# Causal rotary attention, then a feed-forward layer with routed low-rank experts

A Trainium2 kernel in raw Bass, and a series of changes to it. Each change is traced through the code, then its result is given.

The kernel takes 2048 tokens in four chunks of 512. For each chunk the jobs named in PROJECT and FINISH, S and W aside, form a product on the tensor engine, mostly in the PSUM bank pm, which the vector engine consumes in take; job_full and job_fed hand the bank back and forth. Rotated keys and queries are split into three bfloat16 parts, which DMAs from the sync engine stack into kpair and qst. 272 score units rotate through the three slots of ps; the scalar engine exponentiates them into pbuf, GpSimd masks the diagonal ones, and values accumulates in po until evacuate copies it to oT. A bound per chunk decides whether row maxima are also computed and subtracted, and hand-placed semaphores order everything.

## The inputs

The reference program's inputs, by name, type and shape:

~~~text
L0_attn_x: float32 [1, 2048, 128]
L0_attn_w_qkv: float32 [128, 384]
L0_attn_w_out: float32 [128, 128]
L0_ffn_base_W: float32 [128, 128]
L0_ffn_base_b: float32 [128]
L0_ffn_shared_A: float32 [16, 128]
L0_ffn_shared_B: float32 [128, 16]
L0_ffn_routed_A: float32 [6, 16, 128]
L0_ffn_routed_B: float32 [6, 128, 16]
L0_ffn_router_W: float32 [6, 128]
L0_ffn_router_b: float32 [6]
~~~

## The kernel

This version passes the check below.

~~~python
from contextlib import ExitStack
import concourse.bass as bass
import numpy as np
from concourse import mybir
F32 = mybir.dt.float32
BF16 = mybir.dt.bfloat16
I32 = mybir.dt.int32
ALU = mybir.AluOpType
ACT = mybir.ActivationFunctionType
AX = mybir.AxisListType
P = 128
S = 2048
D = 128
H = 16
DH = D // H
NP = H // 2
CH = 512
NC = S // CH
TC = CH // P
NT = S // P
GH = 4
NG = H // GH
E, R = 6, 16
RD = R + E * R
SCALE = DH ** -0.5
EPS = 1e-5
BOUND = 60.0
MASKED = -3.0e38
ONE_ONE = float(np.array([0x3F803F80], np.uint32).view(np.float32)[0])
SLOTS = ((0, 0), (0, 1), (1, 0), (1, 1), (0, 2), (2, 0))
SHIFT = 2 * DH * len(SLOTS)
SHIFT_ROWS = 3
ROWS = SHIFT + 2 * SHIFT_ROWS
NS = 3
NPB = 7
LAG = 5
def plan():
    units, blocks = [], []
    for c in range(NC):
        for g in range(NG):
            work = [("full", kt) for kt in range(4 * c + 1)] + [("ends", 4 * c + 1), ("mid", 4 * c + 2)]
            for n, (kind, kt) in enumerate(work):
                diagonal = kt >= 4 * c
                mine = []
                for pair in ((0, 1),) if kind == "mid" else ((0,), (1,)):
                    mine.append(len(units))
                    units.append(dict(c=c, g=g, kind=kind, kt=kt, pairs=pair, diagonal=diagonal, block=len(blocks)))
                blocks.append(dict(c=c, g=g, kind=kind, kt=kt, units=mine, first=n == 0,
                                   last=n == len(work) - 1, diagonal=diagonal))
    return units, blocks
UNITS, BLOCKS = plan()
MASKS_THROUGH = [sum(u["diagonal"] for u in UNITS[:n + 1]) for n in range(len(UNITS))]
FIRST_UNIT = [next(n for n, u in enumerate(UNITS) if u["c"] == c) for c in range(NC)]
def pieces(unit_kind):
    return {"full": [(0, 0, CH, 0)],
            "ends": [(0, P, CH - P, 0), (2, CH - P, P, CH - P)],
            "mid": [(0, 2 * P, 2 * P, 0)]}[unit_kind]
PROJECT = ("T", "K", "KS", "Q", "QS", "V", "B", "S")
NO_PRODUCT = ("S", "W")
FINISH = ("N0", "N1", "A", "O", "X", "R", "W", "U", "F")
ROOM = {"T": 1.2, "K": 1.4, "KS": 4.5, "Q": 1.4, "QS": 5.0, "V": 1.6, "B": 1.0, "S": 7.0,
        "N0": 1.6, "N1": 1.6, "A": 1.4, "O": 5.5, "X": 1.4, "R": 4.0, "W": 5.0, "U": 1.4, "F": 6.0}
def schedule():
    jobs = [(name, 0) for name in PROJECT[:-1]] + [("T", 1), ("S", 0), ("K", 1)]
    first, at = len(jobs), {}
    for c in range(NC):
        begin = FIRST_UNIT[c]
        end = FIRST_UNIT[c + 1] if c + 1 < NC else len(UNITS)
        at_unit = begin + (LAG + 2 if c else 0)
        ahead = [(name, c + 1) for name in PROJECT[2 if c == 0 else 0:]] if c + 1 < NC else []
        behind = [(name, c - 1) for name in FINISH] if c else []
        spare = (end - begin) - 14 - sum(ROOM[name] for name, _ in ahead + behind)
        more = max(0.0, spare) / max(1, len(ahead + behind)) if c else 0.0
        for job in ahead + behind:
            at.setdefault(min(int(at_unit), end - 1), []).append(len(jobs))
            at_unit += ROOM[job[0]] + (more if job in behind else 0.0)
            jobs.append(job)
    tail = list(range(len(jobs), len(jobs) + len(FINISH)))
    jobs += [(name, NC - 1) for name in FINISH]
    return jobs, first, at, tail
JOBS, FIRST_JOBS, JOBS_AT, TAIL_JOBS = schedule()
JOB = {job: n for n, job in enumerate(JOBS)}
PRODUCTS = [sum(name not in NO_PRODUCT for name, _ in JOBS[:n + 1]) for n in range(len(JOBS))]
def build(nc, x, w_qkv, rope_c, rope_s, w_out, w_down, w_up, w_base, router_b, ident, head_sum,
          pick_sums, own_rows, lower, future, out):
    x_t = x.rearrange("(n p) d -> p n d", p=P)
    out_t = out.rearrange("(n p) d -> p n d", p=P)
    with ExitStack() as ctx:
        def sb(name, shape, dt=F32):
            return ctx.enter_context(nc.sbuf_tensor(name, shape, dt))
        def sem(name):
            return ctx.enter_context(nc.semaphore(name))
        wqkv = sb("wqkv", [P, 5, D])
        wout = sb("wout", [P, D])
        wdown = sb("wdown", [P, RD + E])
        wup = sb("wup", [RD + 1, D])
        wbase = sb("wbase", [P, D])
        rbias = sb("rbias", [P, E])
        idf = sb("idf", [P, P])
        idb = sb("idb", [P, P], BF16)
        hsum = sb("hsum", [P, H])
        pick = sb("pick", [P, GH * (DH + 1)])
        own = sb("own", [P, 2])
        low = sb("low", [P, E, E])
        fut = sb("fut", [P, P])
        futb = sb("futb", [P, P], BF16)
        cosT = sb("cosT", [P, 2, CH])
        sinT = sb("sinT", [P, 2, CH])
        xs = sb("xs", [P, NT, D])
        kst = sb("kst", [P, H, S], BF16)
        kpair = sb("kpair", [P, NP, CH], BF16)
        qst = sb("qst", [P, NP, S], BF16)
        va = sb("va", [P, NT, H, DH + 1])
        pbuf = sb("pbuf", [P, NPB, 2 * CH])
        oT = sb("oT", [P, 2, NG, CH])
        xn = sb("xn", [P, TC, D])
        xnT = sb("xnT", [P, CH])
        rot = sb("rot", [P, 2, CH])
        rest = sb("rest", [P, 2, CH])
        parts = sb("parts", [P, 2, 3, CH], BF16)
        stats = sb("stats", [P, TC, 6])
        mv = sb("mv", [P, TC, 2])
        var = sb("var", [P, TC])
        rstd = sb("rstd", [P, TC])
        sq = sb("sq", [P, TC])
        absmax = sb("absmax", [P, 2])
        kmax = sb("kmax", [P, 1])
        bnd = sb("bnd", [P, 1])
        bmax = sb("bmax", [1, 1])
        flag = sb("flag", [1, NC], I32)
        rec = sb("rec", [P, 2, H])
        att = sb("att", [P, TC, D])
        low_rank = sb("low_rank", [P, TC, P])
        lg = sb("lg", [P, TC, E])
        small = sb("small", [P, TC])
        chosen = sb("chosen", [P, TC])
        gate = sb("gate", [P, TC, E])
        above = sb("above", [P, TC, E, E])
        ties = sb("ties", [P, TC, E, E])
        rank = sb("rank", [P, TC, E])
        rmax = sb("rmax", [P, TC, H])
        mparts = sb("mparts", [P, TC, 2, SHIFT_ROWS, NP])
        mrest = sb("mrest", [P, TC, H])
        mbf = sb("mbf", [P, TC, H], BF16)
        mrow = sb("mrow", [2 * SHIFT_ROWS * NP, CH], BF16)
        ps = ctx.enter_context(nc.psum_tensor("ps", [P, NS, 2, CH], F32))
        po = ctx.enter_context(nc.psum_tensor("po", [P, CH], F32))
        pm = ctx.enter_context(nc.psum_tensor("pm", [P, CH], F32))
        def bank(n):
            name, c = JOBS[n]
            if c == 0 and name in ("K", "KS", "Q", "QS", "V"):
                at = ("K", "KS", "Q", "QS", "V").index(name)
                return ps[:, at // 2, at % 2, :]
            if n == TAIL_JOBS[1]:
                return ps[:, 0, 0, :]
            if n == TAIL_JOBS[-1]:
                return ps[:, 1, 0, :]
            return pm[:, :]
        def fed(n):
            if JOBS[n][1] == 0 and JOBS[n][0] in ("K", "KS", "Q", "QS", "V"):
                return 2
            if n == TAIL_JOBS[1]:
                return PRODUCTS[n - 1]
            return PRODUCTS[n]
        x_in = [sem(f"x_in{c}") for c in range(NC)]
        rope_in = [sem(f"rope_in{c}") for c in range(NC)]
        ident_in, qkv_in, const_in, ffn_in = sem("ident_in"), sem("qkv_in"), sem("const_in"), sem("ffn_in")
        zeroed = sem("zeroed")
        ones_set = sem("ones_set")
        vec = sem("vec")
        parts_ready = sem("parts_ready")
        keys_in = [sem(f"keys_in{c}") for c in range(NC)]
        queries_in = [sem(f"queries_in{c}") for c in range(NC)]
        keys_ready = sem("keys_ready")
        v_ready = sem("v_ready")
        flag_ready = sem("flag_ready")
        job_fed = sem("job_fed")
        job_full = sem("job_full")
        scores_ready = sem("scores_ready")
        exp_ready = sem("exp_ready")
        masked = sem("masked")
        block_done = sem("block_done")
        o_free = sem("o_free")
        logits_ready = sem("logits_ready")
        logits_exp = sem("logits_exp")
        y_ready = sem("y_ready")
        stored = sem("stored")
        max_scores = [sem(f"max_scores{c}") for c in range(NC)]
        max_taken = [sem(f"max_taken{c}") for c in range(NC)]
        max_vec = [sem(f"max_vec{c}") for c in range(NC)]
        max_rows = [sem(f"max_rows{c}") for c in range(NC)]
        max_stacked = [sem(f"max_stacked{c}") for c in range(NC)]
        block = ctx.enter_context(nc.Block())
        def at_flag(engine, c):
            engine.wait_ge(flag_ready, c + 1)
            return engine.value_load(flag[0:1, c:c + 1], min_val=0, max_val=1)
        @block.sync
        def _(sp):
            def load_chunk(c):
                cols = slice(c * CH, (c + 1) * CH)
                sp.dma_start(xs[:, c * TC:(c + 1) * TC, :], x_t[:, c * TC:(c + 1) * TC, :]).then_inc(x_in[c], 16)
                if c == 0:
                    sp.dma_start(idf[:, :], ident).then_inc(ident_in, 16)
                    sp.dma_start(wqkv[:, :, :], w_qkv).then_inc(qkv_in, 16)
                sp.dma_start(cosT[:, c % 2, :], rope_c[:, cols]).then_inc(rope_in[c], 16)
                sp.dma_start(sinT[:, c % 2, :], rope_s[:, cols]).then_inc(rope_in[c], 16)
            def stack(c):
                sp.wait_ge(parts_ready, 2 * c + 1)
                if c:
                    sp.wait_ge(keys_ready, c)
                for r, (part, _) in enumerate(SLOTS):
                    sp.dma_start(kpair[2 * r * DH:2 * (r + 1) * DH, :, :], parts[:, 0, part, :]).then_inc(keys_in[c], 16)
                sp.wait_ge(parts_ready, 2 * c + 2)
                for r, (_, part) in enumerate(SLOTS):
                    sp.dma_start(qst[2 * r * DH:2 * (r + 1) * DH, :, c * CH:(c + 1) * CH],
                                 parts[:, 1, part, :]).then_inc(queries_in[c], 16)
            def stack_maxima(c):
                with sp.If(at_flag(sp, c) > 0):
                    sp.wait_ge(max_rows[c], 1)
                    sp.dma_start(qst[SHIFT:SHIFT + 2 * SHIFT_ROWS, :, c * CH:(c + 1) * CH],
                                 mrow[:, :]).then_inc(max_stacked[c], 16)
                    sp.wait_ge(max_stacked[c], 16)
            def store(c):
                sp.wait_ge(y_ready, c + 1)
                sp.dma_start(out_t[:, c * TC:(c + 1) * TC, :], xs[:, c * TC:(c + 1) * TC, :]).then_inc(stored, 16)
            load_chunk(0)
            for dst, src in ((own, own_rows), (pick, pick_sums), (hsum, head_sum), (fut, future)):
                sp.dma_start(dst[:, :], src).then_inc(const_in, 16)
            sp.dma_start(low[:, :, :], lower).then_inc(const_in, 16)
            load_chunk(1)
            stack(0)
            for dst, src in ((wout, w_out), (wdown, w_down), (wup, w_up), (wbase, w_base), (rbias, router_b)):
                sp.dma_start(dst[:, :], src).then_inc(ffn_in, 16)
            stack_maxima(0)
            for c in range(1, NC):
                stack(c)
                if 2 <= c + 1 < NC:
                    load_chunk(c + 1)
                if c >= 2:
                    store(c - 2)
                stack_maxima(c)
            store(NC - 2)
            store(NC - 1)
            sp.wait_ge(stored, 16 * NC)
        @block.gpsimd
        def _(pool):
            nc.gpsimd.memset(qst[SHIFT:ROWS, :, :].bitcast(F32), 0.0).then_inc(zeroed, 1)
            for u, unit in enumerate(UNITS):
                if not unit["diagonal"]:
                    continue
                pool.wait_ge(exp_ready, u + 1)
                buf = pbuf[:, u % NPB, :]
                if unit["kind"] == "mid":
                    edges = [buf.rearrange("p (h q) -> p h q", h=4)[:, :, 0:P]]
                else:
                    heads = buf.rearrange("p (h q) -> p h q", h=2)
                    edges = [heads[:, :, place:place + P] for _, _, _, place in pieces(unit["kind"])]
                for edge in edges:
                    ins = nc.gpsimd.affine_select(out=edge, in_=edge, compare_op=ALU.is_ge, fill=0.0, base=0,
                                                  pattern=[[0, edge.shape[1]], [1, P]], channel_multiplier=-1)
                ins.then_inc(masked, 1)
        @block.scalar
        def _(act):
            for u, unit in enumerate(UNITS):
                act.wait_ge(scores_ready, u + 1)
                if u >= NPB:
                    act.wait_ge(block_done, UNITS[u - NPB]["block"] + 1)
                nc.scalar.activation(pbuf[:, u % NPB, :], ps[:, u % NS, :, :].rearrange("p b q -> p (b q)"),
                                     ACT.Exp, scale=SCALE).then_inc(exp_ready, 1)
                for n in JOBS_AT.get(u, ()):
                    if JOBS[n][0] == "R":
                        act.wait_ge(logits_ready, JOBS[n][1] + 1)
                        nc.scalar.activation(gate[:, :, :], lg[:, :, :], ACT.Exp).then_inc(logits_exp, 1)
            act.wait_ge(logits_ready, NC)
            nc.scalar.activation(gate[:, :, :], lg[:, :, :], ACT.Exp).then_inc(logits_exp, 1)
        @block.vector
        def _(dve):
            steps = [0]
            def then(ins):
                steps[0] += 1
                ins.then_inc(vec, 1)
                dve.wait_ge(vec, steps[0])
            def inverse_sqrt():
                then(nc.vector.tensor_scalar(var[:, :], mv[:, :, 1], EPS, None, ALU.add))
                then(nc.vector.tensor_scalar(rstd[:, :].bitcast(I32), var[:, :].bitcast(I32), -0.5, float(0x5F3759DF),
                                             ALU.mult, ALU.add))
                for _ in range(3):
                    then(nc.vector.tensor_tensor(sq[:, :], rstd[:, :], rstd[:, :], ALU.mult))
                    then(nc.vector.scalar_tensor_tensor(sq[:, :], sq[:, :], -0.5, var[:, :], ALU.mult, ALU.mult))
                    then(nc.vector.scalar_tensor_tensor(rstd[:, :], sq[:, :], 1.5, rstd[:, :], ALU.add, ALU.mult))
            def layernorm(src):
                for t in range(TC):
                    ins = nc.vector.bn_stats(stats[:, t, :], src(t))
                then(ins)
                for t in range(TC):
                    ins = nc.vector.bn_aggr(mv[:, t, :], stats[:, t, :])
                then(ins)
                inverse_sqrt()
                for t in range(TC):
                    ins = nc.vector.tensor_scalar(xn[:, t, :], src(t), mv[:, t, 0:1], rstd[:, t:t + 1],
                                                  ALU.subtract, ALU.mult)
                then(ins)
            def evacuate(block_index):
                b = BLOCKS[block_index]
                dve.wait_ge(block_done, block_index + 1)
                nc.vector.tensor_copy(oT[:, b["c"] % 2, b["g"], :], po[:, :]).then_inc(o_free, 1)
            def rotate(which, c, product, swapped):
                if not swapped:
                    dve.wait_ge(rope_in[c], 32)
                    then(nc.vector.tensor_tensor(rot[:, which, :], product, cosT[:, c % 2, :], ALU.mult))
                else:
                    then(nc.vector.tensor_tensor(rest[:, which, :], product, sinT[:, c % 2, :], ALU.mult))
                    then(nc.vector.tensor_tensor(rot[:, which, :], rot[:, which, :], rest[:, which, :], ALU.add))
            def split(which, c):
                if c:
                    dve.wait_ge(keys_in[c - 1], 16 * len(SLOTS))
                    dve.wait_ge(queries_in[c - 1], 16 * len(SLOTS))
                whole, left, part = rot[:, which, :], rest[:, which, :], parts[:, which, :, :]
                then(nc.vector.tensor_copy(part[:, 0, :], whole))
                then(nc.vector.tensor_tensor(left, whole, part[:, 0, :], ALU.subtract))
                then(nc.vector.tensor_copy(part[:, 1, :], left))
                nc.vector.tensor_tensor(part[:, 2, :], left, part[:, 1, :], ALU.subtract).then_inc(parts_ready, 1)
            def bound(c):
                then(nc.vector.tensor_reduce(absmax[:, :], rot[:, :, :], AX.X, ALU.max, apply_absolute_value=True))
                if c:
                    then(nc.vector.tensor_tensor(kmax[:, :], kmax[:, :], absmax[:, 0:1], ALU.max))
                else:
                    then(nc.vector.tensor_copy(kmax[:, :], absmax[:, 0:1]))
                then(nc.vector.tensor_tensor(bnd[:, :], absmax[:, 1:2], kmax[:, :], ALU.mult))
            def choose():
                shape = [P, TC, E, E]
                this, other = (gate[:, :, :].unsqueeze(3).broadcast_to(shape), gate[:, :, :].unsqueeze(2).broadcast_to(shape))
                per_token = small[:, :].unsqueeze(2).broadcast_to([P, TC, E])
                then(nc.vector.tensor_tensor(ties[:, :, :, :], other, this, ALU.is_equal))
                nc.vector.tensor_reduce(small[:, :], gate[:, :, :], AX.X, ALU.add)
                then(nc.vector.tensor_tensor(ties[:, :, :, :], ties[:, :, :, :],
                                             low[:, :, :].unsqueeze(1).broadcast_to(shape), ALU.mult))
                then(nc.vector.tensor_tensor(above[:, :, :, :], other, this, ALU.is_gt))
                then(nc.vector.tensor_tensor(above[:, :, :, :], above[:, :, :, :], ties[:, :, :, :], ALU.add))
                then(nc.vector.tensor_reduce(rank[:, :, :], above[:, :, :, :], AX.X, ALU.add))
                then(nc.vector.scalar_tensor_tensor(gate[:, :, :], rank[:, :, :], 1.5, gate[:, :, :], ALU.is_lt, ALU.mult))
                then(nc.vector.tensor_reduce(chosen[:, :], gate[:, :, :], AX.X, ALU.add))
                then(nc.vector.scalar_tensor_tensor(small[:, :], small[:, :], 1e-6, chosen[:, :], ALU.mult, ALU.add))
                then(nc.vector.reciprocal(small[:, :], small[:, :]))
                then(nc.vector.tensor_tensor(gate[:, :, :], gate[:, :, :], per_token, ALU.mult))
            def take(n):
                name, c = JOBS[n]
                if name not in NO_PRODUCT:
                    dve.wait_ge(job_full, PRODUCTS[n])
                tiles = slice(c * TC, (c + 1) * TC)
                product = bank(n)
                by_tile = product.rearrange("p (t d) -> p t d", t=TC)
                if name in ("T", "A", "X"):
                    then(nc.vector.tensor_copy(xnT[:, :], product))
                elif name in ("K", "KS", "Q", "QS"):
                    which = 0 if name[0] == "K" else 1
                    rotate(which, c, product, len(name) == 2)
                    if len(name) == 2:
                        split(which, c)
                    if name == "QS":
                        bound(c)
                elif name == "V":
                    nc.vector.tensor_copy(va[:, tiles, :, 0:DH],
                                          product.rearrange("p (t h d) -> p t h d", t=TC, h=H)).then_inc(v_ready, 1)
                    dve.wait_ge(v_ready, c + 1)
                elif name == "S":
                    dve.wait_ge(keys_in[c], 16 * len(SLOTS))
                    for e in range(2):
                        ins = nc.vector.tensor_scalar(kst[0:ROWS, e::2, c * CH:(c + 1) * CH], kpair[0:ROWS, :, :],
                                                      own[0:ROWS, e:e + 1], None, ALU.mult)
                    ins.then_inc(keys_ready, 1)
                elif name == "B":
                    then(nc.vector.tensor_reduce(bmax[:, :], product[0:1, 0:H], AX.X, ALU.max))
                    nc.vector.tensor_scalar(flag[0:1, c:c + 1], bmax[:, :], BOUND / SCALE, None,
                                            ALU.is_gt).then_inc(flag_ready, 1)
                elif name[0] == "N":
                    two = slice(2 * int(name[1]), 2 * int(name[1]) + 2)
                    heads = product[:, 0:2 * H * (DH + 1)].rearrange("p (t h d) -> p t h d", t=2, h=H)
                    then(nc.vector.reciprocal(rec[:, :, :], heads[:, :, :, DH]))
                    then(nc.vector.tensor_tensor(att[:, two, :].rearrange("p t (h d) -> p t h d", h=H),
                                                 heads[:, :, :, 0:DH],
                                                 rec[:, :, :].unsqueeze(3).broadcast_to([P, 2, H, DH]), ALU.mult))
                elif name == "O":
                    then(nc.vector.tensor_tensor(xs[:, tiles, :], by_tile, xs[:, tiles, :], ALU.add))
                    layernorm(lambda t: xs[:, c * TC + t, :])
                elif name == "R":
                    dve.wait_ge(ffn_in, 16 * 5)
                    nc.vector.tensor_copy(low_rank[:, :, 0:RD], by_tile[:, :, 0:RD])
                    then(nc.vector.tensor_tensor(lg[:, :, :], by_tile[:, :, RD:RD + E],
                                                 rbias[:, :].unsqueeze(1).broadcast_to([P, TC, E]), ALU.add))
                    then(nc.vector.tensor_reduce(small[:, :], lg[:, :, :], AX.X, ALU.max))
                    nc.vector.tensor_tensor(lg[:, :, :], lg[:, :, :], small[:, :].unsqueeze(2).broadcast_to([P, TC, E]),
                                            ALU.subtract).then_inc(logits_ready, 1)
                elif name == "W":
                    dve.wait_ge(logits_exp, c + 1)
                    choose()
                    routed = low_rank[:, :, R:RD].rearrange("p t (e r) -> p t e r", e=E)
                    then(nc.vector.tensor_tensor(routed, routed,
                                                 gate[:, :, :].unsqueeze(3).broadcast_to([P, TC, E, R]), ALU.mult))
                elif name == "U":
                    then(nc.vector.tensor_copy(att[0:RD + 1, :, :].rearrange("p t d -> p (t d)"), product[0:RD + 1, :]))
                elif name == "F":
                    nc.vector.tensor_tensor(xs[:, tiles, :], by_tile, xs[:, tiles, :], ALU.add).then_inc(y_ready, 1)
                    dve.wait_ge(y_ready, c + 1)
                if n + 1 < len(JOBS) and JOBS[n + 1][0] == "T":
                    normalise(JOBS[n + 1][1])
                if n + 1 < len(JOBS) and JOBS[n + 1][0] not in NO_PRODUCT:
                    nc.vector.engine_nop().then_inc(job_fed, 1)
            def normalise(c):
                dve.wait_ge(x_in[c], 16)
                layernorm(lambda t: xs[:, c * TC + t, :])
            def row_maxima(c):
                with dve.If(at_flag(dve, c) > 0):
                    for t in range(TC):
                        width = (c * TC + t + 1) * P
                        with dve.Fori(0, NP) as pair:
                            for e in range(2):
                                dve.wait_ge(max_scores[c], t * H + pair * 2 + (e + 1))
                                nc.vector.tensor_reduce(
                                    rmax[:, t, bass.ds(pair * 2 + e, 1)],
                                    ps[:, :, :, :].rearrange("p a b q -> p (a b q)")[:, 0:width],
                                    AX.X, ALU.max).then_inc(max_taken[c], 1)
                    dve.wait_ge(max_taken[c], TC * H)
                    n = [0]
                    def after(ins):
                        n[0] += 1
                        ins.then_inc(max_vec[c], 1)
                        dve.wait_ge(max_vec[c], n[0])
                    after(nc.vector.tensor_scalar(mrest[:, :, :], rmax[:, :, :], -1.0, None, ALU.mult))
                    by_half = mbf[:, :, :].rearrange("p t (n e) -> p t e n", e=2)
                    for part in range(SHIFT_ROWS):
                        after(nc.vector.tensor_copy(mbf[:, :, :], mrest[:, :, :]))
                        for t in range(TC):
                            after(nc.vector.tensor_copy(mparts[:, t, :, part, :], by_half[:, t, :, :]))
                        if part + 1 < SHIFT_ROWS:
                            after(nc.vector.tensor_tensor(mrest[:, :, :], mrest[:, :, :], mbf[:, :, :], ALU.subtract))
                    dve.wait_ge(max_scores[c], TC * H + 1)
                    nc.vector.tensor_copy(mrow[:, :], ps[0:2 * SHIFT_ROWS * NP, 0, 0, :]).then_inc(max_rows[c], 1)
                    dve.wait_ge(max_rows[c], 1)
                nc.vector.engine_nop()
            nc.vector.memset(po[:, :], 0.0).then_inc(ones_set, 1)
            nc.vector.memset(va[:, :, :, DH:DH + 1], 1.0).then_inc(ones_set, 1)
            nc.vector.memset(kpair[SHIFT:ROWS, :, :].bitcast(F32), ONE_ONE).then_inc(ones_set, 1)
            nc.vector.memset(low_rank[:, :, RD:P], 1.0).then_inc(ones_set, 1)
            normalise(0)
            nc.vector.engine_nop().then_inc(job_fed, 1)
            for n in range(FIRST_JOBS):
                take(n)
                if n == 0:
                    dve.wait_ge(ident_in, 16)
                    dve.wait_ge(const_in, 16 * 5)
                    nc.vector.tensor_copy(idb[:, :], idf[:, :]).then_inc(ones_set, 1)
                    nc.vector.tensor_copy(futb[:, :], fut[:, :]).then_inc(ones_set, 1)
            row_maxima(0)
            ends = {b["units"][-1] + LAG: n for n, b in enumerate(BLOCKS) if b["last"]}
            for u in range(len(UNITS)):
                if u in FIRST_UNIT[1:]:
                    row_maxima(FIRST_UNIT.index(u))
                if u in ends:
                    evacuate(ends[u])
                for n in JOBS_AT.get(u, ()):
                    take(n)
            evacuate(len(BLOCKS) - 1)
            for n in TAIL_JOBS:
                take(n)
        @block.tensor
        def _(pe):
            def scores(u):
                unit = UNITS[u]
                c, g, kt = unit["c"], unit["g"], unit["kt"]
                if u >= NS:
                    pe.wait_ge(exp_ready, u - NS + 1)
                per_pair = len(unit["pairs"])
                for at, pair in enumerate(unit["pairs"]):
                    for e in range(2):
                        head = g * GH + pair * 2 + e
                        for dk, q0, n, place in pieces(unit["kind"]):
                            bank = e if per_pair == 1 else at
                            place += 0 if per_pair == 1 else e * 2 * P
                            key = (kt + dk) * P
                            q = c * CH + q0
                            ins = nc.tensor.matmul(ps[:, u % NS, bank, place:place + n], kst[0:ROWS, head, key:key + P],
                                                   qst[0:ROWS, g * 2 + pair, q:q + n], start=True, stop=True)
                ins.then_inc(scores_ready, 1)
            def values(b):
                blk = BLOCKS[b]
                last_unit = blk["units"][-1]
                if blk["diagonal"]:
                    pe.wait_ge(masked, MASKS_THROUGH[last_unit])
                else:
                    pe.wait_ge(exp_ready, last_unit + 1)
                if blk["first"]:
                    pe.wait_ge(v_ready, blk["c"] + 1)
                    group = blk["c"] * NG + blk["g"]
                    if group:
                        pe.wait_ge(o_free, group)
                what = pieces(blk["kind"])
                for i, (dk, q0, n, place) in enumerate(what):
                    for j in range(GH):
                        head = blk["g"] * GH + j
                        if blk["kind"] == "mid":
                            buf, at = last_unit, j * 2 * P
                        else:
                            buf, at = blk["units"][j // 2], (j % 2) * CH + place
                        ins = nc.tensor.matmul(po[32 * j:32 * j + DH + 1, q0:q0 + n], va[:, blk["kt"] + dk, head, :],
                                               pbuf[:, buf % NPB, at:at + n], start=blk["first"],
                                               stop=blk["last"] and i + 1 == len(what), skip_group_check=True)
                ins.then_inc(block_done, 1)
            def base(product):
                for t in range(TC):
                    nc.tensor.matmul(product[:, t * P:(t + 1) * P], xnT[:, t * P:(t + 1) * P], wbase[:, :],
                                     start=t == 0, stop=False, skip_group_check=True)
            def job(n):
                name, c = JOBS[n]
                if name in NO_PRODUCT:
                    return
                pe.wait_ge(job_fed, fed(n))
                product = bank(n)
                tile = lambda t: slice(t * P, (t + 1) * P)
                if name in ("T", "A", "X"):
                    src = {"T": xn, "A": att, "X": xn}[name]
                    for t in range(TC):
                        ins = nc.tensor.transpose(product[:, tile(t)], src[:, t, :], idf[:, :])
                elif name in ("K", "KS", "Q", "QS"):
                    which = ("K", "KS", "Q", "QS").index(name)
                    ins = nc.tensor.matmul(product, wqkv[:, which, :], xnT[:, :], start=True, stop=True)
                elif name == "V":
                    for t in range(TC):
                        ins = nc.tensor.matmul(product[:, tile(t)], xnT[:, tile(t)], wqkv[:, 4, :], start=True, stop=True)
                elif name == "B":
                    pe.wait_ge(const_in, 16 * 5)
                    ins = nc.tensor.matmul(product[0:1, 0:H], bnd[:, :], hsum[:, :], start=True, stop=True)
                elif name[0] == "N":
                    pe.wait_ge(o_free, (c + 1) * NG)
                    width = GH * (DH + 1)
                    for i in range(2):
                        for g in range(NG):
                            at = (i * NG + g) * width
                            ins = nc.tensor.matmul(product[:, at:at + width], oT[:, c % 2, g, tile(2 * int(name[1]) + i)],
                                                   pick[:, :], start=True, stop=True)
                elif name == "O":
                    pe.wait_ge(ffn_in, 16 * 5)
                    for t in range(TC):
                        ins = nc.tensor.matmul(product[:, tile(t)], xnT[:, tile(t)], wout[:, :], start=True, stop=True)
                elif name == "R":
                    for t in range(TC):
                        ins = nc.tensor.matmul(product[:, t * P:t * P + RD + E], xnT[:, tile(t)], wdown[:, :],
                                               start=True, stop=True)
                    if n in TAIL_JOBS:
                        ins.then_inc(job_full, 1)
                        base(bank(TAIL_JOBS[-1]))
                        return
                elif name == "U":
                    for t in range(TC):
                        ins = nc.tensor.transpose(product[0:RD + 1, tile(t)], low_rank[:, t, 0:RD + 1], idf[:, :])
                elif name == "F":
                    if n not in TAIL_JOBS:
                        base(product)
                    for t in range(TC):
                        ins = nc.tensor.matmul(product[:, tile(t)], att[0:RD + 1, t, :], wup[:, :], start=False, stop=True,
                                               skip_group_check=True)
                ins.then_inc(job_full, 1)
            def row_maxima(c):
                with pe.If(at_flag(pe, c) > 0):
                    if c:
                        pe.wait_ge(exp_ready, FIRST_UNIT[c])
                    for t in range(TC):
                        tile = c * TC + t
                        keys = (tile + 1) * P
                        with pe.Fori(0, NP) as pair:
                            for e in range(2):
                                if t == 0 and e == 0:
                                    with pe.If(pair > 0):
                                        pe.wait_ge(max_taken[c], pair * 2)
                                    pe.nop()
                                else:
                                    pe.wait_ge(max_taken[c], t * H + pair * 2 + e)
                                for k0 in range(0, keys, CH):
                                    n = min(CH, keys - k0)
                                    bank = k0 // CH
                                    edge = k0 + n == keys
                                    ins = nc.tensor.matmul(ps[:, bank // 2, bank % 2, 0:n],
                                                           qst[0:ROWS, bass.ds(pair, 1), tile * P:(tile + 1) * P],
                                                           kst[0:ROWS, bass.ds(pair * 2 + e, 1), k0:k0 + n],
                                                           start=True, stop=not edge, skip_group_check=True)
                                ins = nc.tensor.matmul(ps[:, bank // 2, bank % 2, n - P:n], idb[:, :], futb[:, :],
                                                       start=False, stop=True, skip_group_check=True)
                                ins.then_inc(max_scores[c], 1)
                    pe.wait_ge(max_taken[c], TC * H)
                    pe.wait_ge(max_vec[c], 1 + SHIFT_ROWS * (1 + TC) + SHIFT_ROWS - 1)
                    rows = 2 * SHIFT_ROWS * NP
                    for t in range(TC):
                        ins = nc.tensor.transpose(ps[0:rows, 0, 0, t * P:(t + 1) * P],
                                                  mparts[:, t, :, :, :].rearrange("p a b n -> p (a b n)"), idf[:, :])
                    ins.then_inc(max_scores[c], 1)
                    pe.wait_ge(max_stacked[c], 16)
                pe.nop()
            pe.wait_ge(ident_in, 16)
            pe.wait_ge(qkv_in, 16)
            for n in range(FIRST_JOBS):
                job(n)
            pe.wait_ge(ones_set, 6)
            pe.wait_ge(zeroed, 1)
            due = {}
            for b, blk in enumerate(BLOCKS):
                due.setdefault(blk["units"][-1] + LAG, []).append(b)
            for u in range(len(UNITS)):
                if u in FIRST_UNIT:
                    c = FIRST_UNIT.index(u)
                    pe.wait_ge(keys_ready, c + 1)
                    pe.wait_ge(queries_in[c], 16 * len(SLOTS))
                    row_maxima(c)
                scores(u)
                for b in due.get(u, ()):
                    values(b)
                for n in JOBS_AT.get(u, ()):
                    job(n)
            for u in range(len(UNITS), len(UNITS) + LAG):
                for b in due.get(u, ()):
                    values(b)
            for n in TAIL_JOBS:
                job(n)
def rope_tables(order):
    inv = (np.float32(1.0) / np.float32(10000.0) ** (np.arange(0, DH, 2, dtype=np.float32) / np.float32(DH))).astype(np.float32)
    angle = (np.arange(S, dtype=np.float32)[:, None] * inv[None, :]).astype(np.float32)
    half = DH // 2
    d = order % DH
    cos, sin = np.cos(angle), np.sin(angle)
    sign = np.where(d < half, -1.0, 1.0).astype(np.float32)
    return np.ascontiguousarray(cos[:, d % half].T), np.ascontiguousarray((sin[:, d % half] * sign).T)
def kernel(L0_attn_x, L0_attn_w_qkv, L0_attn_w_out, L0_ffn_base_W, L0_ffn_base_b, L0_ffn_shared_A,
           L0_ffn_shared_B, L0_ffn_routed_A, L0_ffn_routed_B, L0_ffn_router_W, L0_ffn_router_b):
    from concourse import bacc
    from concourse.bass_utils import run_bass_kernel_spmd
    e, d, n = np.meshgrid(np.arange(2), np.arange(DH), np.arange(NP), indexing="ij")
    order = ((2 * n + e) * DH + d).reshape(-1)
    swapped = ((2 * n + e) * DH + (d + DH // 2) % DH).reshape(-1)
    w = np.asarray(L0_attn_w_qkv)
    w_q, w_k, w_v = w[:, :D], w[:, D:2 * D], w[:, 2 * D:]
    cos, sin = rope_tables(order)
    arrays = {
        "x": np.asarray(L0_attn_x).reshape(S, D),
        "w_qkv": np.stack([w_k[:, order], w_k[:, swapped], w_q[:, order], w_q[:, swapped], w_v], axis=1),
        "rope_c": cos,
        "rope_s": sin,
        "w_out": np.asarray(L0_attn_w_out),
        "w_down": np.concatenate([np.asarray(L0_ffn_shared_A), np.asarray(L0_ffn_routed_A).reshape(E * R, D),
                                  np.asarray(L0_ffn_router_W)]).T,
        "w_up": np.concatenate([np.asarray(L0_ffn_shared_B).T,
                                np.asarray(L0_ffn_routed_B).transpose(0, 2, 1).reshape(E * R, D),
                                np.asarray(L0_ffn_base_b)[None, :]]),
        "w_base": np.asarray(L0_ffn_base_W).T,
        "router_b": np.broadcast_to(np.asarray(L0_ffn_router_b)[None, :], (P, E)),
        "ident": np.eye(P, dtype=np.float32),
        "head_sum": (order[:, None] // DH == np.arange(H)[None, :]).astype(np.float32),
        "pick_sums": np.eye(P, dtype=np.float32).reshape(P, GH, P // GH)[:, :, :DH + 1].reshape(P, -1),
        "own_rows": (np.concatenate([np.arange(SHIFT) // DH % 2, np.arange(P - SHIFT) // SHIFT_ROWS])[:, None]
                     == np.arange(2)[None, :]).astype(np.float32),
        "lower": np.broadcast_to(np.tril(np.ones((E, E), np.float32), -1)[None], (P, E, E)),
        "future": np.triu(np.full((P, P), MASKED, np.float32), 1),
    }
    arrays = {name: np.ascontiguousarray(a) for name, a in arrays.items()}
    nc = bacc.Bacc("TRN2", target_bir_lowering=False, num_devices=1)
    args = {name: nc.dram_tensor(f"{name}_dram", a.shape, F32, kind="ExternalInput").ap() for name, a in arrays.items()}
    out = nc.dram_tensor("out_dram", (S, D), F32, kind="ExternalOutput").ap()
    build(nc, **args, out=out)
    result = run_bass_kernel_spmd(nc, [{f"{name}_dram": a for name, a in arrays.items()}], core_ids=[0])
    return result.results[0]["out_dram"].reshape(1, S, D)
~~~

## The check

Each version is built for the chip and then run in the instruction-level simulator with its race detector on. The run must end, and the outputs must be finite and agree with the reference within bounds. A version can fail by a data race (a PSUM bank conflict among them), a semaphore race, a deadlock, NaN or inf, wrong values, a read of memory that it has not written, or a refusal by the build. The simulator fills memory that was never written with NaN and refuses most reads of bytes that still belong to an earlier tile.

## Change 1, to the kernel above

~~~diff
--- before.py
+++ after.py
@@ -404,7 +404,7 @@
                     dve.wait_ge(y_ready, c + 1)
                 if n + 1 < len(JOBS) and JOBS[n + 1][0] == "T":
                     normalise(JOBS[n + 1][1])
-                if n + 1 < len(JOBS) and JOBS[n + 1][0] not in NO_PRODUCT:
+                if n + 1 < len(JOBS) and name not in ("R", "S"):
                     nc.vector.engine_nop().then_inc(job_fed, 1)
             def normalise(c):
                 dve.wait_ge(x_in[c], 16)
~~~

The job_fed increment that follows a job in take is now skipped after R and S, where it was skipped before a job listed in NO_PRODUCT. Two things are to be checked: whether every T transpose still reads xn after normalise has written it when S precedes that T, and whether the job_fed count still reaches, and never runs ahead of, what fed asks around R and W.

`JOBS` opens with T, K, KS, Q, QS, V, B of chunk 0, then T 1, S 0, K 1, so T 2, behind S 1, is the only T behind an S. `normalise(2)` runs inside take of S 1, yet `job_fed` reaches 15, which `fed` returns for T 2, after B 1. S 1 sits at unit 13. Later, at unit 19 + `LAG` = 24, the vector engine evacuates block 11 and raises `o_free` to 4. The tensor engine meets `pe.wait_ge(o_free, group)` with group 4 at unit 26 and runs T 2 at unit 27. `normalise` ends in a `then`, so `xn` is written before that fourth increment. T 1 and T 3 follow B 0 and F 0, where `normalise` precedes the nop.

After R the count stays at `PRODUCTS` of R, and W adds the one that U asks for, under either condition. The increment that followed an S now follows the job before it. K 1 needs `xnT` from T 1, and the N0 jobs need `pm` after B's read; both are finished, and S touches neither.

Verdict: it passes the check.

Result: the version passed the check.

## Change 2, on top of change 1

~~~diff
--- before.py
+++ after.py
@@ -31,6 +31,8 @@
 SHIFT = 2 * DH * len(SLOTS)
 SHIFT_ROWS = 3
 ROWS = SHIFT + 2 * SHIFT_ROWS
+K_ORDER = sorted((part, slot) for slot, (part, _) in enumerate(SLOTS))
+Q_ORDER = sorted((part, slot) for slot, (_, part) in enumerate(SLOTS))
 NS = 3
 NPB = 7
 LAG = 5
@@ -55,19 +57,23 @@
     return {"full": [(0, 0, CH, 0)],
             "ends": [(0, P, CH - P, 0), (2, CH - P, P, CH - P)],
             "mid": [(0, 2 * P, 2 * P, 0)]}[unit_kind]
-PROJECT = ("T", "K", "KS", "Q", "QS", "V", "B", "S")
+PROJECT = ("T", "K", "KS", "Q", "QS", "S", "B", "V")
 NO_PRODUCT = ("S", "W")
 FINISH = ("N0", "N1", "A", "O", "X", "R", "W", "U", "F")
-ROOM = {"T": 1.2, "K": 1.4, "KS": 4.5, "Q": 1.4, "QS": 5.0, "V": 1.6, "B": 1.0, "S": 7.0,
-        "N0": 1.6, "N1": 1.6, "A": 1.4, "O": 5.5, "X": 1.4, "R": 4.0, "W": 5.0, "U": 1.4, "F": 6.0}
+ROOM = {"T": 1.3, "K": 1.4, "KS": 4.6, "Q": 1.4, "QS": 4.0, "S": 3.6, "B": 1.2, "V": 7.0,
+        "N0": 1.6, "N1": 1.6, "A": 1.4, "O": 6.5, "X": 1.4, "R": 4.0, "W": 5.0, "U": 1.6, "F": 7.0}
+WARM = {"N0": 3, "A": 4, "O": 3, "X": 22, "R": 3, "U": 26, "F": 3}
+WARM_START = 14
+FIRST_AT = 4
 def schedule():
-    jobs = [(name, 0) for name in PROJECT[:-1]] + [("T", 1), ("S", 0), ("K", 1)]
+    jobs = [(name, 0) for name in PROJECT]
     first, at = len(jobs), {}
+    at_unit = FIRST_AT
     for c in range(NC):
         begin = FIRST_UNIT[c]
         end = FIRST_UNIT[c + 1] if c + 1 < NC else len(UNITS)
-        at_unit = begin + (LAG + 2 if c else 0)
-        ahead = [(name, c + 1) for name in PROJECT[2 if c == 0 else 0:]] if c + 1 < NC else []
+        at_unit = max(at_unit, begin + (LAG + 2 if c else 0))
+        ahead = [(name, c + 1) for name in PROJECT] if c + 1 < NC else []
         behind = [(name, c - 1) for name in FINISH] if c else []
         spare = (end - begin) - 14 - sum(ROOM[name] for name, _ in ahead + behind)
         more = max(0.0, spare) / max(1, len(ahead + behind)) if c else 0.0
@@ -167,6 +173,7 @@
         ident_in, qkv_in, const_in, ffn_in = sem("ident_in"), sem("qkv_in"), sem("const_in"), sem("ffn_in")
         zeroed = sem("zeroed")
         ones_set = sem("ones_set")
+        warm_ready = sem("warm_ready")
         vec = sem("vec")
         parts_ready = sem("parts_ready")
         keys_in = [sem(f"keys_in{c}") for c in range(NC)]
@@ -205,13 +212,13 @@
                 sp.dma_start(cosT[:, c % 2, :], rope_c[:, cols]).then_inc(rope_in[c], 16)
                 sp.dma_start(sinT[:, c % 2, :], rope_s[:, cols]).then_inc(rope_in[c], 16)
             def stack(c):
-                sp.wait_ge(parts_ready, 2 * c + 1)
                 if c:
                     sp.wait_ge(keys_ready, c)
-                for r, (part, _) in enumerate(SLOTS):
+                for part, r in K_ORDER:
+                    sp.wait_ge(parts_ready, 6 * c + part + 1)
                     sp.dma_start(kpair[2 * r * DH:2 * (r + 1) * DH, :, :], parts[:, 0, part, :]).then_inc(keys_in[c], 16)
-                sp.wait_ge(parts_ready, 2 * c + 2)
-                for r, (_, part) in enumerate(SLOTS):
+                for part, r in Q_ORDER:
+                    sp.wait_ge(parts_ready, 6 * c + 3 + part + 1)
                     sp.dma_start(qst[2 * r * DH:2 * (r + 1) * DH, :, c * CH:(c + 1) * CH],
                                  parts[:, 1, part, :]).then_inc(queries_in[c], 16)
             def stack_maxima(c):
@@ -316,9 +323,12 @@
                     dve.wait_ge(keys_in[c - 1], 16 * len(SLOTS))
                     dve.wait_ge(queries_in[c - 1], 16 * len(SLOTS))
                 whole, left, part = rot[:, which, :], rest[:, which, :], parts[:, which, :, :]
-                then(nc.vector.tensor_copy(part[:, 0, :], whole))
+                done = 6 * c + 3 * which
+                nc.vector.tensor_copy(part[:, 0, :], whole).then_inc(parts_ready, 1)
+                dve.wait_ge(parts_ready, done + 1)
                 then(nc.vector.tensor_tensor(left, whole, part[:, 0, :], ALU.subtract))
-                then(nc.vector.tensor_copy(part[:, 1, :], left))
+                nc.vector.tensor_copy(part[:, 1, :], left).then_inc(parts_ready, 1)
+                dve.wait_ge(parts_ready, done + 2)
                 nc.vector.tensor_tensor(part[:, 2, :], left, part[:, 1, :], ALU.subtract).then_inc(parts_ready, 1)
             def bound(c):
                 then(nc.vector.tensor_reduce(absmax[:, :], rot[:, :, :], AX.X, ALU.max, apply_absolute_value=True))
@@ -442,6 +452,7 @@
             nc.vector.memset(va[:, :, :, DH:DH + 1], 1.0).then_inc(ones_set, 1)
             nc.vector.memset(kpair[SHIFT:ROWS, :, :].bitcast(F32), ONE_ONE).then_inc(ones_set, 1)
             nc.vector.memset(low_rank[:, :, RD:P], 1.0).then_inc(ones_set, 1)
+            nc.vector.memset(xnT[:, :], 0.0).then_inc(warm_ready, 1)
             normalise(0)
             nc.vector.engine_nop().then_inc(job_fed, 1)
             for n in range(FIRST_JOBS):
@@ -470,6 +481,8 @@
                 c, g, kt = unit["c"], unit["g"], unit["kt"]
                 if u >= NS:
                     pe.wait_ge(exp_ready, u - NS + 1)
+                elif u == NS - 1:
+                    pe.wait_ge(v_ready, 1)
                 per_pair = len(unit["pairs"])
                 for at, pair in enumerate(unit["pairs"]):
                     for e in range(2):
~~~

The change reorders PROJECT to end in S, B, V, starts the next chunk's jobs at FIRST_AT, signals parts_ready per part, zeroes xnT, and adds a v_ready wait to scores. Two things are to be checked: whether the V product in ps is copied out before scores overwrites its slot, and whether each parts_ready threshold in stack covers the part that its DMA reads.

`bank` puts chunk 0's V product in `ps[:, 2, 0, :]`, and V is taken after S and B, so neither `keys_ready` nor `flag_ready` covers its copy into `va`. That copy raises `v_ready`. Slots 0 and 1 held K, KS, Q, QS; before scores(0) the tensor engine waits for 96 on `queries_in[0]`, whose last DMA follows the sixth `parts_ready`, behind all reads of those four products. A taken `row_maxima(0)` has at most 512 keys and writes bank 0 only. scores(2) is the first to write slot 2, and there `elif u == NS - 1:` waits for `v_ready` 1. The V matmul was issued before the unit loop, so this wait is met.

`split` raises `parts_ready` to `6 * c + 3 * which` plus 1, 2, 3 as parts 0, 1, 2 are written. `stack` asks for `6 * c + part + 1` and `6 * c + 3 + part + 1`, exactly those counts: key part 2 of chunk 1 waits for 9. The next chunk's `split` waits for 96 on both `keys_in` and `queries_in` before overwriting. The `xnT` memset precedes T 0's write on the same engine, and between them stand the `then` waits of `normalise(0)` on later vector instructions, which cover the memset.

Verdict: it passes the check.

Result: the version passed the check.

## Change 3, to the kernel above

~~~diff
--- before.py
+++ after.py
@@ -55,14 +55,18 @@
     return {"full": [(0, 0, CH, 0)],
             "ends": [(0, P, CH - P, 0), (2, CH - P, P, CH - P)],
             "mid": [(0, 2 * P, 2 * P, 0)]}[unit_kind]
-PROJECT = ("T", "K", "KS", "Q", "QS", "V", "B", "S")
+PROJECT = ("T", "K", "KS", "Q", "QS", "S", "B", "V")
 NO_PRODUCT = ("S", "W")
 FINISH = ("N0", "N1", "A", "O", "X", "R", "W", "U", "F")
-ROOM = {"T": 1.2, "K": 1.4, "KS": 4.5, "Q": 1.4, "QS": 5.0, "V": 1.6, "B": 1.0, "S": 7.0,
-        "N0": 1.6, "N1": 1.6, "A": 1.4, "O": 5.5, "X": 1.4, "R": 4.0, "W": 5.0, "U": 1.4, "F": 6.0}
+ROOM = {"T": 1.3, "K": 1.4, "KS": 4.6, "Q": 1.4, "QS": 4.0, "S": 3.6, "B": 1.2, "V": 7.0,
+        "N0": 1.6, "N1": 1.6, "A": 1.4, "O": 6.5, "X": 1.4, "R": 4.0, "W": 5.0, "U": 1.6, "F": 7.0}
+WARM = {"N0": 3, "A": 4, "O": 3, "X": 22, "R": 3, "U": 26, "F": 3}
+WARM_START = 14
+FIRST_AT = 4
 def schedule():
-    jobs = [(name, 0) for name in PROJECT[:-1]] + [("T", 1), ("S", 0), ("K", 1)]
+    jobs = [(name, 0) for name in PROJECT]
     first, at = len(jobs), {}
+    at_unit = FIRST_AT
     for c in range(NC):
         begin = FIRST_UNIT[c]
         end = FIRST_UNIT[c + 1] if c + 1 < NC else len(UNITS)
~~~

The change reorders PROJECT to end in S, B, V, adjusts ROOM, adds warm-up constants, and makes the opening jobs of schedule exactly chunk 0's PROJECT. Two things are to be checked: whether the first chunk's V product in ps is copied out before scores writes that slot, and whether JOBS still holds every PROJECT job, T and K included, for each chunk.

Chunk 0's V goes to `ps[:, 2, 0, :]` and is taken last of the eight opening jobs. The line `at_unit = begin + (LAG + 2 if c else 0)` still gives 0 for chunk 0, so KS of chunk 1 stands at unit 0, right after scores(0). It waits for `job_fed` 8, which the vector engine raises only after take of V 0 has waited for `v_ready` 1. scores(2), the first writer of slot 2, comes later, so V is safe.

The opening list no longer appends T 1 and K 1, while `ahead` still takes `PROJECT[2 if c == 0 else 0:]` for chunk 1. Chunk 1 therefore has KS, Q, QS, S, B, V and no T or K. `take` calls `normalise` only before a T, so `normalise(1)` never runs, and `xnT` still holds chunk 0 when chunk 1's four products read it. `rot[:, 0, :]` still holds chunk 0's finished keys, and KS adds onto them.

All counters still advance, so the run ends, with queries, keys and values of tokens 512 to 1023 built from tokens 0 to 511. Those outputs are wrong.

Verdict: it gives wrong values.

Result: the version gave wrong values.

~~~text
output 0 (1, 2048, 128): relative error 8.478e-02 (under 2e-2 is asked for); farthest at (0, 721, 18): 0.10722783207893372 for -1.0003626346588135
~~~

## Change 4, on top of change 2

~~~diff
--- before.py
+++ after.py
@@ -65,6 +65,32 @@
 WARM = {"N0": 3, "A": 4, "O": 3, "X": 22, "R": 3, "U": 26, "F": 3}
 WARM_START = 14
 FIRST_AT = 4
+def plan():
+    units, blocks = [], []
+    for c in range(NC):
+        for g in range(NG):
+            work = [("full", kt) for kt in range(4 * c + 1)] + [("ends", 4 * c + 1), ("mid", 4 * c + 2)]
+            for n, (kind, kt) in enumerate(work):
+                diagonal = kt >= 4 * c
+                mine = []
+                for pair in ((0, 1),) if kind == "mid" else ((0,), (1,)):
+                    mine.append(len(units))
+                    units.append(dict(c=c, g=g, kind=kind, kt=kt, pairs=pair, diagonal=diagonal, block=len(blocks)))
+                blocks.append(dict(c=c, g=g, kind=kind, kt=kt, units=mine, first=n == 0,
+                                   last=n == len(work) - 1, diagonal=diagonal))
+    return units, blocks
+UNITS, BLOCKS = plan()
+MASKS_THROUGH = [sum(u["diagonal"] for u in UNITS[:n + 1]) for n in range(len(UNITS))]
+FIRST_UNIT = [next(n for n, u in enumerate(UNITS) if u["c"] == c) for c in range(NC)]
+def pieces(unit_kind):
+    return {"full": [(0, 0, CH, 0)],
+            "ends": [(0, P, CH - P, 0), (2, CH - P, P, CH - P)],
+            "mid": [(0, 2 * P, 2 * P, 0)]}[unit_kind]
+PROJECT = ("T", "K", "KS", "Q", "QS", "S", "B", "V")
+NO_PRODUCT = ("S", "W")
+FINISH = ("N0", "N1", "A", "O", "X", "R", "W", "U", "F")
+ROOM = {"T": 1.2, "K": 1.4, "KS": 4.5, "Q": 1.4, "QS": 5.0, "V": 1.6, "B": 1.0, "S": 7.0,
+        "N0": 1.6, "N1": 1.6, "A": 1.4, "O": 5.5, "X": 1.4, "R": 4.0, "W": 5.0, "U": 1.4, "F": 6.0}
 def schedule():
     jobs = [(name, 0) for name in PROJECT]
     first, at = len(jobs), {}
@@ -481,8 +507,6 @@
                 c, g, kt = unit["c"], unit["g"], unit["kt"]
                 if u >= NS:
                     pe.wait_ge(exp_ready, u - NS + 1)
-                elif u == NS - 1:
-                    pe.wait_ge(v_ready, 1)
                 per_pair = len(unit["pairs"])
                 for at, pair in enumerate(unit["pairs"]):
                     for e in range(2):
@@ -608,6 +632,11 @@
                     ins.then_inc(max_scores[c], 1)
                     pe.wait_ge(max_stacked[c], 16)
                 pe.nop()
+            def keep_warm(times, zeros):
+                for _ in range(times):
+                    nc.tensor.matmul(ps[:, NS - 1, 1, :], zeros[0:ROWS, 0:P], zeros[0:ROWS, 0:CH], start=True, stop=True)
+            pe.wait_ge(warm_ready, 1)
+            keep_warm(WARM_START, xnT[:, :].bitcast(BF16))
             pe.wait_ge(ident_in, 16)
             pe.wait_ge(qkv_in, 16)
             for n in range(FIRST_JOBS):
@@ -632,6 +661,7 @@
                 for b in due.get(u, ()):
                     values(b)
             for n in TAIL_JOBS:
+                keep_warm(WARM.get(JOBS[n][0], 0), kst[:, 0, :])
                 job(n)
 def rope_tables(order):
     inv = (np.float32(1.0) / np.float32(10000.0) ** (np.arange(0, DH, 2, dtype=np.float32) / np.float32(DH))).astype(np.float32)
~~~

The change repeats the planning definitions with the earlier ROOM values, removes the v_ready wait from scores, and adds keep_warm matmuls at the start and in the tail. Two things are to be checked: whether keep_warm writes ps[:, NS - 1, 1, :] only while it holds nothing still to be read, and whether the first V product leaves ps before scores writes slot NS - 1.

`keep_warm` writes `ps[:, NS - 1, 1, :]`, bank 5. The 14 opening matmuls follow the `xnT` memset through `warm_ready`, and chunk 0's K, KS, Q, QS, V occupy banks 0 to 4. In the tail, the last `values` has waited for the full `masked` count, which GpSimd reaches only after `exp_ready` 272; the exponential of unit 269, slot 2's last, has read bank 5. Tail products lie in `pm` and banks 0 and 2. This place holds, and the repeated `plan` and `PROJECT` rebuild the same lists.

Chunk 0's V product lies in `ps[:, 2, 0, :]`, bank 4, and the vector engine copies it after S and B. Before scores(0) the tensor engine waits for `keys_ready` 1, `queries_in[0]` 96 and `flag_ready` 1; the newest of these is B's flag, one job before the V copy. For u below `NS`, `scores` waits for nothing, and T 1, the next job, stands at unit 4. Unit 2 is an "ends" unit whose first matmul writes 384 columns of bank 4, unordered with the vector engine's read. The Trainium skill's PSUM page says such accesses collide: a data race.

Verdict: it fails with a data race.

Result: the version failed with a data race.

~~~text
PsumBankConflict: PSUM bank conflict (core 0): PE WRITE(ps) and the earlier DVE READ(ps) both use PSUM bank 4, partitions 0-31, and nothing orders them: the earlier instruction is DVE instruction #60 and engine PE is only synchronized with DVE instructions through #58. Two engines may not access one 2048-byte PSUM bank within the same 32-partition quadrant at the same time, reads included and whether or not their bytes overlap (here partitions 0-127 on DVE and 0-127 on PE): the bank is one single-ported RAM per partition and the hardware does not arbitrate. On trn2 the NEFF runs to completion and NRT reports TRAINIUM_NC_ERROR_TYPE_PSUM_COLLISION (NRT_EXEC_COMPLETED_WITH_ERR, code 1004), a colliding read can return corrupted data and a colliding Activation or DVE write is mostly dropped; measured for every pairing of a PE write, an Activation read or write and a DVE read or write in one block, clean across quadrants and across banks. Order the two with a semaphore wait, or put them on different banks. (neuron-cc's scheduler fences such pairs, in a pass concourse does not run; Tile serializes the accesses to each PSUM bank.)
[cut]
~~~

## Change 5, on top of change 2

~~~diff
--- before.py
+++ after.py
@@ -213,7 +213,7 @@
                 sp.dma_start(sinT[:, c % 2, :], rope_s[:, cols]).then_inc(rope_in[c], 16)
             def stack(c):
                 if c:
-                    sp.wait_ge(keys_ready, c)
+                    sp.wait_ge(keys_ready, 2 * c)
                 for part, r in K_ORDER:
                     sp.wait_ge(parts_ready, 6 * c + part + 1)
                     sp.dma_start(kpair[2 * r * DH:2 * (r + 1) * DH, :, :], parts[:, 0, part, :]).then_inc(keys_in[c], 16)
@@ -231,6 +231,7 @@
                 sp.wait_ge(y_ready, c + 1)
                 sp.dma_start(out_t[:, c * TC:(c + 1) * TC, :], xs[:, c * TC:(c + 1) * TC, :]).then_inc(stored, 16)
             load_chunk(0)
+            load_chunk(1)
             for dst, src in ((own, own_rows), (pick, pick_sums), (hsum, head_sum), (fut, future)):
                 sp.dma_start(dst[:, :], src).then_inc(const_in, 16)
             sp.dma_start(low[:, :, :], lower).then_inc(const_in, 16)
@@ -608,6 +609,11 @@
                     ins.then_inc(max_scores[c], 1)
                     pe.wait_ge(max_stacked[c], 16)
                 pe.nop()
+            def keep_warm(times, zeros):
+                for _ in range(times):
+                    nc.tensor.matmul(ps[:, NS - 1, 1, :], zeros[0:ROWS, 0:P], zeros[0:ROWS, 0:CH], start=True, stop=True)
+            pe.wait_ge(warm_ready, 1)
+            keep_warm(WARM_START, xnT[:, :].bitcast(BF16))
             pe.wait_ge(ident_in, 16)
             pe.wait_ge(qkv_in, 16)
             for n in range(FIRST_JOBS):
@@ -632,6 +638,7 @@
                 for b in due.get(u, ()):
                     values(b)
             for n in TAIL_JOBS:
+                keep_warm(WARM.get(JOBS[n][0], 0), kst[:, 0, :])
                 job(n)
 def rope_tables(order):
     inv = (np.float32(1.0) / np.float32(10000.0) ** (np.arange(0, DH, 2, dtype=np.float32) / np.float32(DH))).astype(np.float32)
~~~

The change makes stack wait for keys_ready at 2 * c, adds a load_chunk(1) call right after load_chunk(0), and adds keep_warm matmuls. Two things are to be checked: whether keys_ready can reach 2 * c before stack(c) issues its DMAs, and whether the waits on x_in[1] and rope_in[1] cover every DMA that writes chunk 1's parts of xs, cosT and sinT.

In take of S two `tensor_scalar` run, and only the last carries `ins.then_inc(keys_ready, 1)`: one increment per chunk. stack(1) waits for 2, so it needs S 1. S 1 waits for 96 on `keys_in[1]`, from six DMAs that stack(1) has not issued. That circle is a deadlock, but it shows only once all engines stand still.

`load_chunk(1)` is now called twice on the sync engine, after `load_chunk(0)` and again after the five constant loads, with no wait between. Both calls write `xs[:, 4:8, :]` and both add 16 to `x_in[1]`. The Trainium skill's DMA page says descriptors of one queue start in order but may finish writing out of order; only a completion wait orders them. The second write of `xs` is thus a data race, met as the opening loads are issued, before any stack.

`normalise(1)` waits for 16 of 32 and `rotate` for 32 of 64. The bytes are identical, but eight engines finishing both `xs` loads already give 16 on a chip, with the other eight engines' rows not landed.

Verdict: it fails with a data race.

Result: the version failed with a data race.

~~~text
RaceCondition: Single-core race (core 0)
WRITE(xs) without proper synchronization with prior op WRITE(xs) that updates x_in1 to 16, but this WRITE only waited on x_in1 >= 0. Both are SDMA packets (numbered per (queue, engine) ring, over the whole run, in the order their producers registered them): prior is packets on HWDGE queue of SP (qSPDynamicHW) engines 0,1,2,3,4,5,6,7,8,9,10,11,12,13,14,15 (#5 on engine 0); current is packets on HWDGE queue of SP (qSPDynamicHW) engines 0,1,2,3,4,5,6,7,8,9,10,11,12,13,14,15 (#13 on engine 0): same ring (engine 0), but no packet from #5 up to (not including) #13 carries DMB or WB, and a bit on the [cut]
[cut]
~~~

## Change 6, on top of change 2

~~~diff
--- before.py
+++ after.py
@@ -234,7 +234,6 @@
             for dst, src in ((own, own_rows), (pick, pick_sums), (hsum, head_sum), (fut, future)):
                 sp.dma_start(dst[:, :], src).then_inc(const_in, 16)
             sp.dma_start(low[:, :, :], lower).then_inc(const_in, 16)
-            load_chunk(1)
             stack(0)
             for dst, src in ((wout, w_out), (wdown, w_down), (wup, w_up), (wbase, w_base), (rbias, router_b)):
                 sp.dma_start(dst[:, :], src).then_inc(ffn_in, 16)
@@ -252,6 +251,8 @@
         @block.gpsimd
         def _(pool):
             nc.gpsimd.memset(qst[SHIFT:ROWS, :, :].bitcast(F32), 0.0).then_inc(zeroed, 1)
+            pool.wait_ge(zeroed, 1)
+            nc.gpsimd.memset(va[:, :, :, DH:DH + 1], 1.0).then_inc(zeroed, 1)
             for u, unit in enumerate(UNITS):
                 if not unit["diagonal"]:
                     continue
@@ -608,6 +609,11 @@
                     ins.then_inc(max_scores[c], 1)
                     pe.wait_ge(max_stacked[c], 16)
                 pe.nop()
+            def keep_warm(times, zeros):
+                for _ in range(times):
+                    nc.tensor.matmul(ps[:, NS - 1, 1, :], zeros[0:ROWS, 0:P], zeros[0:ROWS, 0:CH], start=True, stop=True)
+            pe.wait_ge(warm_ready, 1)
+            keep_warm(WARM_START, xnT[:, :].bitcast(BF16))
             pe.wait_ge(ident_in, 16)
             pe.wait_ge(qkv_in, 16)
             for n in range(FIRST_JOBS):
@@ -632,6 +638,7 @@
                 for b in due.get(u, ()):
                     values(b)
             for n in TAIL_JOBS:
+                keep_warm(WARM.get(JOBS[n][0], 0), kst[:, 0, :])
                 job(n)
 def rope_tables(order):
     inv = (np.float32(1.0) / np.float32(10000.0) ** (np.arange(0, DH, 2, dtype=np.float32) / np.float32(DH))).astype(np.float32)
~~~

The change removes the load_chunk(1) call before stack(0), adds a gpsimd memset of the ones column of va that increments zeroed, and adds keep_warm matmuls. Two things are to be checked: whether all writes to the ones column of va are ordered with each other and before values reads it, and whether x_in[1] and rope_in[1] still reach what normalise and rotate await.

Two memsets set `va[:, :, :, DH:DH + 1]` to 1.0. The vector engine's raises `ones_set`; GpSimd's new one raises `zeroed` to 2. Before it GpSimd waits only at `pool.wait_ge(zeroed, 1)`, which its own `qst` memset meets. GpSimd never waits on `ones_set`, and the vector engine never waits on `zeroed`, so two engines write the same bytes with no order: a data race. The tensor engine asks for `zeroed` 1, which does not cover the new memset, but the first `values` also waits on `masked`, which GpSimd raises only after that memset, so the read is ordered; the two writes are not. Both writers store 1.0, so a chip's bytes would be unharmed here; the detector's rule is what breaks.

The removed call was the only `load_chunk(1)`: the loop's `if 2 <= c + 1 < NC:` loads chunks 2 and 3. `x_in[1]` and `rope_in[1]` stay 0, and `normalise(1)`, called in take of V 0, waits for 16 without end. This second fault would hang a chip. The race is met first, because a deadlock exists only when every engine stands still, while GpSimd's second memset needs nothing but its first.

Verdict: it fails with a data race.

Result: the version failed with a data race.

~~~text
RaceCondition: Single-core race (core 0)
WRITE(va) without proper synchronization with prior op WRITE(va) which is DVE instruction #2, but this WRITE is only synchronized with DVE instructions through #0.
Prior Instruction I-1268 : DVE Memset out=[dt.float32@va_set+8:[[2304, 128], [9, 256]]] mode=Const constant=1065353216  update:S[ones_set]++1
Current Instruction I-253 :  PL Memset wait:S[zeroed]>=1 out=[dt.float32@va_set+8:[[2304, 128], [9, 256]]] mode=Const constant=1065353216  update:S[zeroed]++1
~~~
